# A change to a kernel

A Trainium2 kernel in raw Bass. Each change is traced through the code before it is run; then its result is given, and at the end why.

## The inputs

The reference program's inputs, by name, type and shape:

~~~text
x: float32 [32, 128, 1024]
ctx_4096: float32 [32, 128, 1024]
L0_xattn_Wq: float32 [64, 128]
L0_xattn_bq: float32 [64]
L0_xattn_Wk: float32 [64, 128]
L0_xattn_bk: float32 [64]
L0_xattn_Wv: float32 [128, 128]
L0_xattn_bv: float32 [128]
L0_ffn_weight: float32 [1024, 1024]
L0_ffn_bias: float32 [1024]
L0_ffn_gate_w: float32 [8, 1024]
L0_ffn_in_channel_scale: float32 [8, 1024]
L0_ffn_out_channel_scale: float32 [8, 1024]
L1_xattn_Wq: float32 [1024, 1024]
L1_xattn_bq: float32 [1024]
L1_xattn_Wk: float32 [1024, 1024]
L1_xattn_bk: float32 [1024]
L1_ffn_A: float32 [8, 16, 1024]
L1_ffn_B: float32 [8, 1024, 16]
L1_ffn_Wr: float32 [8, 1024]
L1_ffn_br: float32 [8]
~~~

## The kernel

This version passes the check below. Parts that the changes do not touch are left out, as marked.

~~~python
from contextlib import ExitStack
import concourse.bass as bass
from concourse import mybir
F32 = mybir.dt.float32
F32R = mybir.dt.float32r
ALU = mybir.AluOpType
ACT = mybir.ActivationFunctionType
AX_X = mybir.AxisListType.X
P = 128
HALF = 512
EPS = 1e-5
class Steps:
    def __init__(self, sem, per):
        self.sem, self.per = sem, per
# ... lines 15 to 22 left out
def build(nc, x, ctx_, wq0, bq0, wk0, bk0, wv0, bv0, w_ffn, b_ffn, gate, ics, ocs,
          wq1, bq1, wk1, bk1, a1, b1, wr1, br1, out):
    NB, S, D = x.shape
    DQK = wq0.shape[0]
# ... lines 27 to 29 left out
    T = D // P
    SCALE1 = float(D) ** -0.5
    LORA = 2.0 * E
    TS = T // 2
    assert S == P and HR == P and 2 * DQK == P and D == 2 * HALF
    top = ExitStack()
    with top:
        def sb(name, shape, dt=F32, stack=top):
            return stack.enter_context(nc.sbuf_tensor(name, shape, dt))
        def sem(name, stack=top):
            return stack.enter_context(nc.semaphore(name))
# ... lines 41 to 43 left out
        wqkT = sb("wqkT", [P, P])
# ... lines 45 to 58 left out
        with ExitStack() as before:
            ics_f = sb("ics_f", [96, D], F32, before)
            ocs_f = sb("ocs_f", [96, D], F32, before)
        ics3 = sb("ics3", [96, D], F32R)
        ocs3 = sb("ocs3", [96, D], F32R)
# ... lines 64 to 77 stand in the diff
        lowT = sb("lowT", [P, T, HR + E])
# ... lines 79 to 81 left out
        with ExitStack() as shared_memory:
            c_in = sb("c_in", [P, D], F32, shared_memory)
            xn = sb("xn", [P, D], F32, shared_memory)
        y_hi = sb("y_hi", [P, T, P], F32R)
        y_lo = sb("y_lo", [P, T, P], F32R)
        c_loaded = sem("c_loaded")
        xn_loaded = sem("xn_loaded")
        with ExitStack() as tmp:
# ... lines 90 to 98 left out
            STAGES = 4
            m_stage = sb("m_stage", [P, STAGES, HALF], F32R, tmp)
            bias_cols = sb("bias_cols", [P, 2 * T], F32, tmp)
            scale_hi = bias_rows[64:96, :]
            bank = [tmp.enter_context(nc.psum_tensor(f"setup{i}", [P, HALF], F32)) for i in range(8)]
# ... lines 104 to 124 left out
            m_hi_made = sem("m_hi_made", tmp)
# ... lines 126 to 130 left out
            m_stored = [sem(f"m_stored{i}", tmp) for i in range(STAGES)]
            f_order = list(range(TS, T)) + list(range(TS))
# ... lines 133 to 141 left out
            def columns(i):
                return slice((i % 2) * HALF, (i % 2 + 1) * HALF)
            def key_columns(ft):
                return slice((ft % TS) * P, (ft % TS + 1) * P)
            with nc.Block() as block:
                @block.sync
                def _(sp):
# ... lines 149 to 153 left out
                    for i in range(2):
                        sp.dma_start(wk_nat_late[:, i * TS:(i + 1) * TS, :],
                                     wk1[i * HALF:(i + 1) * HALF, 0:HALF].rearrange("(t p) f -> p t f", p=P)).then_inc(wk_late_in[i], 16)
# ... lines 157 to 168 left out
                    sp.dma_start(c_in[:, :], ctx_[0]).then_inc(c_loaded, 16)
                    sp.dma_start(xn[:, :], x[0]).then_inc(xn_loaded, 16)
                    for dst, src in ((bqk_col[0:DQK, :], bq0.unsqueeze(1)), (bqk_col[DQK:P, :], bk0.unsqueeze(1)),
                                     (bv_col[:, :], bv0.unsqueeze(1)), (br_rows[:, :], br1.partition_broadcast(P))):
# ... lines 173 to 181 stand in the diff
                        if (kind, i) == ("b", 1):
                            sp.wait_ge(scales_split, 6)
                            sp.dma_start(bias_rows[:, :], b_ffn.partition_broadcast(P)).then_inc(bias_rows_in, 16)
                        if (kind, i) == ("sign", T - 1):
# ... lines 186 to 192 stand in the diff
                def _(pool):
# ... lines 194 to 206 left out
                def _(act):
                    for t in range(T):
                        act.wait_ge(rows_in[t], 2 * 16)
                        nc.scalar.activation(wq_hi[:, t, :], wq_nat[:, t, :], ACT.Identity).then_inc(wq_hi_made, 1)
# ... lines 211 to 228 left out
                def _(dve):
# ... lines 230 to 272 left out
                    for n, (kind, i) in enumerate(groups):
# ... lines 274 to 288 left out
                        elif kind == "b":
                            turned = s[:, :].rearrange("q (t p) -> q t p", t=4)
                            hi, lo = (b[:, :].rearrange("q (p t) -> q t p", t=T)[:, 4 * i:4 * i + 4, :] for b in (bT_hi, bT_lo))
                            nc.vector.tensor_copy(hi, turned).then_inc(b_hi_made, 1)
                            dve.wait_ge(b_hi_made, i + 1)
                            last = nc.vector.tensor_tensor(lo, turned, hi.bitcast(F32), ALU.subtract)
                        elif kind == "bk_col":
                            nc.vector.tensor_copy(key_bias[:, :], s[:, 0:T])
                            last = nc.vector.tensor_copy(bqbk[:, :], s[:, T:T + 1])
# ... lines 298 to 304 stand in the diff
                            last = nc.vector.tensor_copy(query_bias[:, columns(i)], s[:, :])
                        last.then_inc(copied, 1)
                @block.tensor
                def _(pe):
                    mm = nc.tensor.matmul
# ... lines 310 to 402 left out
        q_hl = sb("q_hl", [P, D], F32R)
# ... lines 404 to 419 stand in the diff
        res = sb("res", [P, D])
        xnT = sb("xnT", [P, T, P])
        den_wide = xnT[:, 0:2, :].rearrange("p t c -> p (t c)")
# ... lines 423 to 450 left out
        def psum(name, shape):
            return top.enter_context(nc.psum_tensor(name, shape, F32))
        scores = [psum(f"scores{i}", [P, D]) for i in range(2)]
        acc = psum("acc", [P, D])
        shared = [psum(f"shared{i}", [P, HALF]) for i in range(2)]
# ... lines 456 to 461 left out
        normed = [sem(f"normed{i}") for i in range(4)]
        cT_done = sem("cT_done")
        qk_done = sem("qk_done")
# ... lines 465 to 467 left out
        kw_unit_done = sem("kw_unit_done")
        m_loaded = [sem(f"m_loaded{i}") for i in range(SLOTS)]
# ... lines 470 to 472 left out
        den_done = sem("den_done")
# ... lines 474 to 480 stand in the diff
        route_done = sem("route_done")
# ... lines 482 to 485 left out
        sc1_done = sem("sc1_done")
# ... lines 487 to 491 left out
        cT_hi_ready = sem("cT_hi_ready")
        cT_lo_ready = sem("cT_lo_ready")
# ... lines 494 to 500 left out
        kw_ready = sem("kw_ready")
# ... lines 502 to 505 left out
        p_summed = sem("p_summed")
# ... lines 507 to 513 stand in the diff
        biased = sem("biased")
# ... lines 515 to 540 left out
        TURN_NORM, TURN_EVICT, TURN_SOFT = 40, 4, 8
# ... lines 542 to 547 stand in the diff
            if isinstance(b, int):
# ... lines 549 to 566 stand in the diff
                        sp.dma_start(c_val[:, :], ctx_[c]).then_inc(val_loaded, 16)
# ... lines 568 to 587 stand in the diff
                        sp.dma_start(q_m[DQK:P, :].bitcast(F32), q_hl[0:DQK, :].bitcast(F32)).then_inc(doubled, 16)
                        sp.wait_ge(k_hi_ready, nth(2, b, 2))
                        sp.dma_start(k_hh[0:DQK, :].bitcast(F32), k_hh[DQK:P, :].bitcast(F32)).then_inc(doubled, 16)
# ... lines 591 to 597 stand in the diff
                iterations(sp, body)
                sp.wait_ge(stored, 16 * NB)
            @block.gpsimd
            def _(pool):
# ... lines 602 to 607 left out
                def norm_scale(i, b):
                    pool.wait_ge(var_ready[i], nth(1, b, 1))
                    pool.wait_ge(normed[i], nth(2, b - 1, 2) if i == 3 else nth(1, b - 1, 1))
                    pool_norm[i].begin(b)
# ... lines 612 to 618 stand in the diff
                        pool.wait_ge(out_ready, nth(2, c - 1, 2))
                        nc.gpsimd.tensor_tensor(res[:, :], x1[:, :], bias_rows[:, :], ALU.add).then_inc(biased, 1)
                    if chain:
                        norm_scale(2, c)
                    if prepare:
                        norm_scale(0, b)
                    if prepare and not attend:
                        constants()
                    if chain:
                        norm_scale(3, c)
                    if attend:
                        norm_scale(1, a)
                iterations(pool, body)
            @block.scalar
            def _(act):
                def normalize(i, b, to, src, columns=slice(0, D)):
                    act.wait_ge(shift_ready[i], nth(1, b, 1))
                    nc.scalar.activation(to[:, columns], src[:, columns], ACT.Identity, bias=shift[i][:, :],
                                         scale=rstd[i][:, :]).then_inc(normed[i], 1)
                def normalize_half(i, b, h, to, src):
                    act.wait_ge(shift_ready[i], nth(1, b, 1))
                    nc.scalar.activation(to[:, half(h)], src[:, half(h)], ACT.Identity, bias=shift[i][:, :],
                                         scale=rstd[i][:, :]).then_inc(normed[i], 1)
                def first_rows(c, banks):
                    act.wait_ge(xnT_done[1], nth(2, c, 1))
                    nc.scalar.activation(tile4(xnT, 0), banks[0], ACT.Identity).then_inc(xnT_a_ready[1], 1)
                    act.wait_ge(xnT_done[1], nth(2, c, 2))
                    nc.scalar.activation(tile4(xnT, 1), banks[1], ACT.Identity).then_inc(xnT_b_ready[1], 1)
                def evict_den(a, h):
                    act.wait_ge(den_turned, nth(2, a, h + 1))
                    act.wait_ge(x1_ready, nth(2, a - 1, 2))
                    nc.scalar.activation(den_rows[:, half(h)], scores[1][:, half(h)], ACT.Identity).then_inc(den_rows_ready, 1)
# ... lines 651 to 657 stand in the diff
                        normalize(1, c, xn_1, x1)
                        act.wait_ge(low_done, nth(1, c - 1, 1))
                        first_rows(c, (shared[0][:, :], shared[1][:, :]))
                    if chain:
                        act.wait_ge(gate_done, nth(1, c, 1))
                        nc.scalar.activation(gate_parts[:, :], shared[0][:, 0:P], ACT.Identity).then_inc(gate_parts_ready, 1)
                        act.wait_ge(r_max_ready, nth(1, c, 1))
                        nc.scalar.activation(r_exp[0][:, :], shared[0][:, P:P + E], ACT.Exp, bias=r_max[0][:, :],
                                             accum_out=r_sum[0][:, :]).then_inc(r_exp_ready, 1)
                        act.wait_ge(routeT_done, nth(1, c, 1))
# ... lines 668 to 676 stand in the diff
                            act.wait_ge(ffn_done, nth(2, c - 1, 2))
                            nc.scalar.activation(tile4(y_hi, h), tile4(xnT, h), ACT.Identity).then_inc(y_hi_ready, 1)
                    if chain:
                        for h in range(2):
                            act.wait_ge(oscale_done, nth(2, c, h + 1))
# ... lines 682 to 689 stand in the diff
                        if attend:
# ... lines 691 to 693 left out
                            nc.scalar.activation(prob[s % 2][:, :], scores[s % 2][:, :], ACT.Exp).then_inc(exp_ready, 1)
# ... lines 695 to 700 stand in the diff
                            nc.scalar.activation(p_hi[s % 2][:, :], prob[s % 2][:, :], ACT.Identity).then_inc(p_hi_ready, 1)
                        if chain and s == 3:
                            act.wait_ge(x2_ready, nth(2, c, 2))
                            normalize(2, c, xn_2, res, slice(0, D) if attend else half(0))
                        if chain and s == 6:
                            act_chain.begin(c)
                            act.wait_ge(s_max_ready, nth(1, c, 1))
                            act_chain.chain(act, nc.scalar.activation(r_bias[:, :], r_max[1][:, :], ACT.Identity, scale=SCALE1))
                            act_chain.end()
# ... lines 710 to 721 stand in the diff
                            nc.scalar.activation(q_hl[0:DQK, half(h)], scores[0][0:DQK, half(h)], ACT.Identity,
                                                 bias=bqk_col[0:DQK, :]).then_inc(q_hi_ready, 1)
                            nc.scalar.activation(k_hh[DQK:P, half(h)], scores[0][DQK:P, half(h)], ACT.Identity,
# ... lines 725 to 736 stand in the diff
# ... lines 737 to 744 left out
                    if chain:
                        act.wait_ge(sc1_done, nth(1, c, 1))
                        transposed_half(3, c)
                    if attend and not prepare:
                        act.wait_ge(xnT_done[3], nth(2, c, 2))
                        nc.scalar.activation(tile4(xnT, 1), shared[1][:, :], ACT.Identity).then_inc(xnT_b_ready[3], 1)
# ... lines 751 to 770 left out
            def _(dve):
# ... lines 772 to 809 left out
                def x1_half(a, h):
                    dve.wait_ge(den_rows_ready, nth(2, a, h + 1))
                    dve_attend.chain(dve, nc.vector.tensor_tensor(den_rows[:, half(h)], acc[:, half(h)], den_rows[:, half(h)], ALU.mult))
                    nc.vector.scalar_tensor_tensor(x1[:, half(h)], den_rows[:, half(h)], bv_col[:, :], x1[:, half(h)],
                                                   ALU.add, ALU.add).then_inc(x1_ready, 1)
                def y_remainder(c, h):
                    dve.wait_ge(y_hi_ready, nth(2, c, h + 1))
                    dve.wait_ge(ffn_done, nth(2, c - 1, 2))
                    nc.vector.tensor_tensor(tile4(y_lo, h), tile4(xnT, h), tile4(y_hi, h).bitcast(F32),
                                            ALU.subtract).then_inc(y_lo_ready, 1)
                def results(c, products):
                    dve.wait_ge(stored, nth(16, c - 1, 16))
                    dve.wait_ge(lora_scale_ready, nth(1, c, 1))
                    for h in range(2):
# ... lines 824 to 841 stand in the diff
# ... lines 842 to 896 left out
                    for s in range(T):
# ... lines 898 to 924 left out
                        if prepare and s == 3:
                            dve.wait_ge(xn_loaded, nth(16, b, 16))
                            dve_prepare.begin(b)
                            statistics(dve_prepare, 0, b, xn)
                            dve_prepare.end()
                        if chain and s == 4:
# ... lines 931 to 938 stand in the diff
                    if chain:
                        for h in (1, 0):
                            dve.wait_ge(att_done, nth(2, c, 2 - h))
                            nc.vector.scalar_tensor_tensor(res[:, half(h)], shared[h][:, :], r_inv[1][:, :], res[:, half(h)],
                                                           ALU.mult, ALU.add).then_inc(x3_ready, 1)
# ... lines 944 to 952 left out
                    if prepare:
                        for h in range(2):
# ... lines 955 to 957 left out
                            nc.vector.scalar_tensor_tensor(q_hl[DQK:P, half(h)], scores[0][0:DQK, half(h)], bqk_col[0:DQK, :],
                                                           q_hl[0:DQK, half(h)].bitcast(F32), ALU.add,
# ... lines 960 to 970 stand in the diff
# ... lines 971 to 1018 left out
            def _(pe):
                mm = nc.tensor.matmul
# ... lines 1021 to 1023 left out
                def transposes(h, src, semaphore, bank=None):
                    bank = shared[h][:, :] if bank is None else bank
                    for j in range(4):
                        t = 4 * h + j
                        last = nc.tensor.transpose(bank[:, j * P:(j + 1) * P], src[:, t * P:(t + 1) * P], ident[:, :])
                    last.then_inc(semaphore, 1)
# ... lines 1030 to 1034 left out
                def query_scores(a, t):
# ... lines 1036 to 1042 left out
                        pe.wait_ge(row_max, nth(8, a, t - 1))
# ... lines 1044 to 1061 stand in the diff
                def feed_forward(h, fs):
                    for f in fs:
                        mm(shared[h][:, :], y_hi[:, f, :], signT[:, f, half(h)], start=f == 0, stop=False)
                        last = mm(shared[h][:, :], y_lo[:, f, :], signT[:, f, half(h)], start=False, stop=f == T - 1)
# ... lines 1066 to 1094 left out
                def out_products(c, banks):
                    pe.wait_ge(lowT_hi_ready, nth(1, c, 1))
                    mm(banks[0], lowT_hi[:, :], bT_hi[:, half(0)], start=True, stop=False)
                    mm(banks[0], lowT_hi[:, :], bT_lo[:, half(0)], start=False, stop=False)
                    pe.wait_ge(lowT_lo_ready, nth(1, c, 1))
                    mm(banks[0], lowT_lo[:, :], bT_hi[:, half(0)], start=False, stop=True).then_inc(out_done, 1)
# ... lines 1101 to 1108 stand in the diff
                            query_scores(a, t)
                        if chain and attend and t == 1:
                            pe.wait_ge(normed[1], nth(1, c, 1))
                            for h in range(2):
# ... lines 1113 to 1119 stand in the diff
                                if r == 1:
# ... lines 1121 to 1143 left out
                            keep_busy(TURN_SOFT)
# ... lines 1145 to 1156 stand in the diff
                        pe.wait_ge(row_max, nth(8, a, 8))
                        nc.tensor.transpose(scores[0][0:T, 0:P], neg_max[:, :], ident[:, :]).then_inc(max_turned, 1)
# ... lines 1159 to 1178 left out
                    for s in range(T):
                        if attend and s + 2 < T:
                            key_scores(a, s + 2)
                        if chain and s == 3:
                            pe.wait_ge(normed[2], nth(1, c, 1))
# ... lines 1184 to 1187 left out
                        if chain and s == 4:
# ... lines 1189 to 1223 stand in the diff
                            for p, first in ((p_sum, True), (prob[1], False)):
                                for g in range(4):
# ... lines 1226 to 1235 stand in the diff
                        if attend:
# ... lines 1237 to 1249 left out
                    if chain:
                        for h in range(2):
                            if last_chain and h == 1:
# ... lines 1253 to 1259 stand in the diff
                        values(0, a)
# ... lines 1261 to 1263 left out
                    if chain:
                        pe.wait_ge(xnT_a_ready[3], nth(1, c, 1))
                        for f in range(T):
                            if f == TS:
                                pe.wait_ge(xnT_b_ready[3], nth(1, c, 1))
# ... lines 1269 to 1275 stand in the diff
                        keep_busy(TURN_SOFT)
                        pe.wait_ge(den_rows_ready, nth(2, a, 2))
                        pe.wait_ge(normed[1], nth(1, a, 1))
                        transposes(0, xn_1, xnT_done[1], scores[1][:, half(0)])
                        pe.wait_ge(other_half, 1)
                        transposes(1, xn_1, xnT_done[1], scores[1][:, half(1)])
                    if chain:
# ... lines 1283 to 1289 stand in the diff
_INS = ['x', 'ctx_4096', 'L0_xattn_Wq', 'L0_xattn_bq', 'L0_xattn_Wk', 'L0_xattn_bk', 'L0_xattn_Wv', 'L0_xattn_bv',
# ... lines 1291 to 1306 left out
~~~

## The check

Each version is built for the chip and then run in the instruction-level simulator with its race detector on. The run must end, and the outputs must be finite and agree with the reference within bounds. A version can fail by a data race, a semaphore race, a deadlock, NaN or inf, wrong values, a read of memory that it has not written, or a refusal by the build. The simulator fills memory that was never written with NaN and refuses most reads of bytes that still belong to an earlier tile.

## Change 1, to the kernel above

~~~diff
--- before.py
+++ after.py
@@ -64,14 +64,21 @@
         bias_rows = sb("bias_rows", [P, D])
         with ExitStack() as before:
             wk_hi = sb("wk_hi", [P, T, T, P], F32R, before)
-        m_hi = sb("m_hi", [P, T, D], F32R)
-        with ExitStack() as before:
-            wk_nat_late = sb("wk_nat_late", [P, T, HALF], F32, before)
-        with ExitStack() as before:
-            wk_lo_late = sb("wk_lo_late", [P, T, HALF], F32R, before)
+        with ExitStack() as whole:
+            m_hi = sb("m_hi", [P, T, D], F32R, whole)
+            with ExitStack() as before:
+                wk_nat_late = sb("wk_nat_late", [P, T, HALF], F32, before)
+            with ExitStack() as before:
+                wk_lo_late = sb("wk_lo_late", [P, T, HALF], F32R, before)
         SLOTS = 8
-        m_ring = sb("m_ring", [P, SLOTS, HALF], F32R)
-        m_low = nc.dram_tensor("m_low", [2 * T, P, HALF], F32, kind="Internal").ap()
+        UNITS = 16
+        m_ring = sb("m_ring", [P, SLOTS, 2, 2, P], F32R)
+        cT_hi = sb("cT_hi", [P, T, 2, P], F32R)
+        cT_lo = sb("cT_lo", [P, T, 2, P], F32R)
+        kwT = sb("kwT", [P, T, 2, P])
+        kw_first = sb("kw_first", [P, TS, 2, P])
+        c_odd = sb("c_odd", [P, D])
+        m_units = nc.dram_tensor("m_units", [2, TS, TS, P, 2, 2, P], F32, kind="Internal").ap()
         key_bias = sb("key_bias", [P, T])
         query_bias = sb("query_bias", [P, D])
         bqbk = sb("bqbk", [P, 1])
@@ -173,9 +180,15 @@
                         sp.dma_start(dst, src).then_inc(small_in, 16)
                     for n, (kind, i) in enumerate(groups):
                         if kind == "m":
+                            g = f_order[i // 2]
+                            sp.wait_ge(m_hi_made, i + 1)
+                            sp.dma_start(m_units[i % 2, :, g // 2, :, 0, g % 2, :].rearrange("f p c -> p f c"),
+                                         m_hi[:, g, columns(i)].rearrange("p (f c) -> p f c", f=TS).bitcast(F32)
+                                         ).then_inc(m_stored[i % STAGES], 16)
                             sp.wait_ge(copied, evicted_by_dve(n + 1))
-                            sp.dma_start(m_low[(i % 2) * T + f_order[i // 2]],
-                                         m_stage[:, i % STAGES, :].bitcast(F32)).then_inc(m_stored[i % STAGES], 16)
+                            sp.dma_start(m_units[i % 2, :, g // 2, :, 1, g % 2, :].rearrange("f p c -> p f c"),
+                                         m_stage[:, i % STAGES, :].rearrange("p (f c) -> p f c", f=TS).bitcast(F32)
+                                         ).then_inc(m_stored[i % STAGES], 16)
                         if (kind, i) == ("m", T - 1):
                             sp.wait_ge(filled, T)
                             sp.dma_start(wf_nat[:, :, :], w_ffn[0:HALF, :].rearrange("(t p) h -> p t h", p=P)).then_inc(wf_in, 16)
@@ -186,7 +199,7 @@
                             sp.wait_ge(filled, n + 1)
                             sp.dma_start(wf_nat[:, :, :], w_ffn[HALF:D, :].rearrange("(t p) h -> p t h", p=P)).then_inc(wf_in, 16)
                     for s in range(STAGES):
-                        sp.wait_ge(m_stored[s], 16 * 2 * T // STAGES)
+                        sp.wait_ge(m_stored[s], 32 * 2 * T // STAGES)
                     sp.wait_ge(bias_rows_in, 16)
                     sp.wait_ge(small_in, 9 * 16)
                 @block.gpsimd
@@ -298,7 +311,7 @@
                         elif kind == "m":
                             dve.wait_ge(m_hi_made, i + 1)
                             if i >= STAGES:
-                                dve.wait_ge(m_stored[i % STAGES], 16 * (i // STAGES))
+                                dve.wait_ge(m_stored[i % STAGES], 32 * (i // STAGES))
                             last = nc.vector.tensor_tensor(m_stage[:, i % STAGES, :], s[:, :],
                                                            m_hi[:, f_order[i // 2], columns(i)].bitcast(F32), ALU.subtract)
                         else:
@@ -404,16 +417,12 @@
         q_m = sb("q_m", [P, D], F32R)
         k_hh = sb("k_hh", [P, D], F32R)
         k_l1 = sb("k_l1", [P, D], F32R)
-        cT_hi = sb("cT_hi", [P, T, P], F32R)
-        cT_lo = sb("cT_lo", [P, T, P], F32R)
         neg_max = sb("neg_max", [P, T])
         prob = [sb(f"prob{i}", [P, D]) for i in range(2)]
         p_hi = [sb(f"p_hi{i}", [P, D], F32R) for i in range(2)]
         p_lo = [sb(f"p_lo{i}", [P, D], F32R) for i in range(2)]
         p_sum = sb("p_sum", [P, D])
         x1 = sb("x1", [P, D])
-        kw = x1
-        kwT = sb("kwT", [P, T, P])
         den_inv = sb("den_inv", [P, T])
         den_rows = prob[0]
         unread = prob[1]
@@ -474,7 +483,8 @@
         den_wide_ready = sem("den_wide_ready")
         den_cols_done = sem("den_cols_done")
         den_turned = sem("den_turned")
-        kwT_done = sem("kwT_done")
+        kw_moved = sem("kw_moved")
+        c_odd_loaded = sem("c_odd_loaded")
         xnT_done = [None] + [sem(f"xnT_done{i}") for i in (1, 2, 3)]
         gate_done = sem("gate_done")
         gate_parts_ready = sem("gate_parts_ready")
@@ -507,7 +517,6 @@
         den_inv_ready = sem("den_inv_ready")
         den_rows_ready = sem("den_rows_ready")
         x1_ready = sem("x1_ready")
-        kwT_ready = sem("kwT_ready")
         key_col_ready = sem("key_col_ready")
         xnT_a_ready = [None] + [sem(f"xnT_a_ready{i}") for i in (1, 2, 3)]
         xnT_b_ready = [None] + [sem(f"xnT_b_ready{i}") for i in (1, 2, 3)]
@@ -542,6 +551,12 @@
         KW_UNITS = (4, 5, 6, 7, 10, 11, 13, 14, 16)
         def half(h):
             return slice(h * HALF, (h + 1) * HALF)
+        def of_pair(buf, j, h):
+            return buf[:, 4 * h:4 * h + 4, j, :]
+        def bank4(bank):
+            return bank[:, :].rearrange("p (t c) -> p t c", t=4)
+        def turned_contexts(k, n):
+            return 2 * k + n
         def tile4(buf, h):
             return buf[:, 4 * h:4 * h + 4, :].rearrange("p t c -> p (t c)")
         def nth(per, b, n):
@@ -549,18 +564,21 @@
                 return max(0, per * min(b, NB - 1) + n)
             return b * per + n
         def iterations(engine, body):
-            for k in range(3):
-                body(k, True, k >= 1, k >= 2)
-            with engine.Fori(3, NB) as k:
-                body(k, True, True, True)
-            body(NB, False, True, True)
-            body(NB + 1, False, False, True)
+            for k in range(4):
+                body(k, k % 2, True, k >= 1, k >= 2)
+            with engine.Fori(4, NB - 1, 2) as k:
+                body(k, 0, True, True, True)
+                body(k + 1, 1, True, True, True)
+            body(NB, 0, False, True, True)
+            body(NB + 1, 1, False, False, True)
         with nc.Block() as block:
             @block.sync
             def _(sp):
-                def low_unit(u):
-                    sp.dma_start(m_ring[:, u % SLOTS, :].bitcast(F32), m_low[u]).then_inc(m_loaded[u % SLOTS], 16)
-                def body(k, prepare, attend, chain):
+                def key_unit(part, u):
+                    sp.dma_start(m_ring[:, u % SLOTS, :, :, :].rearrange("p e g c -> p (e g c)").bitcast(F32),
+                                 m_units[part, u // TS, u % TS].rearrange("p e g c -> p (e g c)")
+                                 ).then_inc(m_loaded[u % SLOTS], 16)
+                def body(k, odd, prepare, attend, chain):
                     b, a, c = k, k - 1, k - 2
                     if chain:
                         sp.wait_ge(att_done, nth(2, c - 1, 2))
@@ -568,20 +586,30 @@
                     if attend:
                         for u in range(12, 16):
                             sp.wait_ge(kw_unit_done, nth(16, a, u - SLOTS + 1))
-                            low_unit(u)
+                            key_unit(1 - odd, u)
+                    if prepare and not odd:
+                        sp.wait_ge(qk_done, nth(2, b - 1, 2))
+                        sp.dma_start(c_odd[:, :], ctx_[b + 1]).then_inc(c_odd_loaded, 16)
                     if prepare:
                         for u in range(SLOTS):
                             if attend:
                                 sp.wait_ge(kw_unit_done, nth(16, a, u + SLOTS + 1))
-                            low_unit(u)
+                            key_unit(odd, u)
                     if prepare and attend:
                         sp.wait_ge(ffn_done, nth(2, c, 2))
-                        sp.wait_ge(cT_done, nth(2, b - 1, 2))
-                        sp.dma_start(c_in[:, :], ctx_[b]).then_inc(c_loaded, 16)
+                        if not odd:
+                            sp.wait_ge(cT_done, turned_contexts(b, 0))
+                            sp.dma_start(c_in[:, :], ctx_[b]).then_inc(c_loaded, 16)
                         sp.wait_ge(v_done, nth(2, b - 1, 2))
                         sp.dma_start(xn[:, :], x[b]).then_inc(xn_loaded, 16)
-                    if attend:
-                        sp.wait_ge(kwT_done, nth(2, a, 2))
+                    if attend and odd:
+                        sp.wait_ge(kw_ready, nth(2, a, 2))
+                        sp.wait_ge(sc1_done, nth(1, c, 1))
+                        sp.dma_start(kwT[:, 0:TS, :, :].rearrange("p f j s -> p (f j s)"),
+                                     kw_first[:, :, :, :].rearrange("p f j s -> p (f j s)")).then_inc(kw_moved, 16)
+                    if attend:
+                        sp.wait_ge(biased, nth(1, c, 1))
+                        sp.wait_ge(normed[1], nth(1, c, 1))
                         sp.dma_start(x1[:, :], x[a]).then_inc(x1_loaded, 16)
                     if prepare:
                         sp.wait_ge(q_hi_ready, nth(2, b, 2))
@@ -591,7 +619,7 @@
                     if prepare:
                         for u in range(8, 12):
                             sp.wait_ge(kw_unit_done, nth(16, b, u - SLOTS + 1))
-                            low_unit(u)
+                            key_unit(odd, u)
                     if chain:
                         sp.wait_ge(out_ready, nth(2, c, 2))
                         sp.dma_start(out[c], result[:, :]).then_inc(stored, 16)
@@ -612,7 +640,7 @@
                     pool_norm[i].chain(pool, nc.gpsimd.tensor_tensor(rstd[i][:, :], var_eps[i][:, :], minus_half[:, :], ALU.pow))
                     nc.gpsimd.tensor_tensor(shift[i][:, :], neg_mean[i][:, :], rstd[i][:, :], ALU.mult).then_inc(shift_ready[i], 1)
                     pool_norm[i].end()
-                def body(k, prepare, attend, chain):
+                def body(k, odd, prepare, attend, chain):
                     b, a, c = k, k - 1, k - 2
                     if chain:
                         pool.wait_ge(x1_ready, nth(2, c, 2))
@@ -651,7 +679,22 @@
                 def transposed_half(i, c):
                     act.wait_ge(xnT_done[i], nth(2, c, 1))
                     nc.scalar.activation(tile4(xnT, 0), shared[0][:, :], ACT.Identity).then_inc(xnT_a_ready[i], 1)
-                def body(k, prepare, attend, chain):
+                def turned_keys(a, odd, h):
+                    act.wait_ge(kw_unit_done, nth(16, a, 8 * h + 8))
+                    if odd:
+                        act.wait_ge(sc1_done, nth(1, a - 2, 1))
+                    else:
+                        act.wait_ge(kw_moved, nth(8, a, 0))
+                    for f in range(2 * h, 2 * h + 2):
+                        to = kwT[:, TS + f, :, :] if odd else kw_first[:, f, :, :]
+                        last = nc.scalar.activation(to.rearrange("p j s -> p (j s)"), acc[:, f * 2 * P:(f + 1) * 2 * P], ACT.Identity,
+                                                    bias=key_bias[:, TS * odd + f:TS * odd + f + 1])
+                    last.then_inc(kw_ready, 1)
+                def context_rounded(k, j, h, n):
+                    act.wait_ge(cT_done, turned_contexts(k, n))
+                    act.wait_ge(kw_unit_done, nth(16, k - 1, 16))
+                    nc.scalar.activation(of_pair(cT_hi, j, h), bank4(shared[h]), ACT.Identity).then_inc(cT_hi_ready, 1)
+                def body(k, odd, prepare, attend, chain):
                     b, a, c = k, k - 1, k - 2
                     if chain and attend:
                         act.wait_ge(xnT_done[3], nth(2, c - 1, 2))
@@ -668,9 +711,7 @@
                         act.wait_ge(oscale_done, nth(2, c - 1, 2))
                         nc.scalar.activation(route3T[:, :], shared[1][0:96, 0:P], ACT.Identity).then_inc(routeT_ready, 1)
                     if attend:
-                        act.wait_ge(kw_unit_done, nth(16, a, 8))
-                        act.wait_ge(biased, nth(1, a - 1, 1))
-                        nc.scalar.activation(kw[:, half(0)], acc[:, half(0)], ACT.Identity).then_inc(kw_ready, 1)
+                        turned_keys(a, 1 - odd, 0)
                     if chain:
                         for h in range(2):
                             act.wait_ge(y_ready, nth(2, c, h + 1))
@@ -682,8 +723,7 @@
                             act.wait_ge(stored, nth(16, c - 1, 16))
                             nc.scalar.activation(oscale[:, half(h)], shared[h][:, :], ACT.Identity).then_inc(oscale_ready, 1)
                     if attend:
-                        act.wait_ge(kw_unit_done, nth(16, a, 16))
-                        nc.scalar.activation(kw[:, half(1)], acc[:, half(1)], ACT.Identity).then_inc(kw_ready, 1)
+                        turned_keys(a, 1 - odd, 1)
                     for s in range(T):
                         if chain and s == 1:
                             act.wait_ge(key_col_ready, nth(1, c, 1))
@@ -695,6 +735,8 @@
                         if chain and s == 4:
                             act.wait_ge(y_lo_ready, nth(2, c, 2))
                             transposed_half(2, c)
+                        if chain and prepare and not odd and s == 6:
+                            context_rounded(k, 1, 1, 1)
                         if attend:
                             act.wait_ge(exp_ready, nth(8, a, s + 1))
                             act.wait_ge(pv_done, nth(8, a, s - 1))
@@ -710,12 +752,15 @@
                             act.wait_ge(attnT_done, nth(1, c - 1, 1))
                             nc.scalar.activation(attn[:, :], shared[0][:, 0:P], ACT.Exp, bias=r_bias[:, :], scale=SCALE1,
                                                  accum_out=r_sum[1][:, :]).then_inc(attn_ready, 1)
-                        if prepare and attend and s == 6:
+                        if prepare and attend and s == 6 and (odd or not chain):
                             normalize(0, b, xn, xn)
                         if chain and s == 6:
                             act.wait_ge(attnT_done, nth(1, c, 1))
                             act.wait_ge(att_done, nth(2, c - 1, 2))
                             nc.scalar.activation(attnT[:, :], shared[1][:, 0:P], ACT.Identity).then_inc(attnT_ready, 1)
+                        if chain and prepare and not odd and s == 6:
+                            context_rounded(k, 1, 0, 2)
+                            normalize(0, b, xn, xn)
                     if prepare:
                         for h in range(2):
                             act.wait_ge(qk_done, nth(2, b, h + 1))
@@ -725,12 +770,12 @@
                                                  bias=bqk_col[DQK:P, :]).then_inc(k_hi_ready, 1)
                     if prepare and not attend:
                         normalize(0, b, xn, xn)
-                    if prepare:
-                        act.wait_ge(cT_done, nth(2, b, 1))
-                        act.wait_ge(kw_unit_done, nth(16, b - 1, 16))
-                        nc.scalar.activation(tile4(cT_hi, 0), shared[0][:, :], ACT.Identity).then_inc(cT_hi_ready, 1)
-                        act.wait_ge(cT_done, nth(2, b, 2))
-                        nc.scalar.activation(tile4(cT_hi, 1), shared[1][:, :], ACT.Identity).then_inc(cT_hi_ready, 1)
+                    if prepare and not attend:
+                        context_rounded(k, 1, 1, 1)
+                        context_rounded(k, 1, 0, 2)
+                    if prepare and not odd:
+                        context_rounded(k, 0, 0, 3)
+                        context_rounded(k, 0, 1, 4)
                     if attend and not prepare:
                         evict_den(a, 0)
                         evict_den(a, 1)
@@ -824,18 +869,16 @@
                         dve.wait_ge(out_done, nth(2, c, h + 1))
                         nc.vector.scalar_tensor_tensor(result[:, half(h)], products[h], r_inv[2][:, :], res[:, half(h)],
                                                        ALU.mult, ALU.add).then_inc(out_ready, 1)
-                def keys_turned(a, h):
-                    dve.wait_ge(sc1_done, nth(1, a - 1, 1))
-                    dve.wait_ge(kwT_done, nth(2, a, 2 - h))
-                    nc.vector.tensor_tensor(kwT[:, 4 * h:4 * h + 4, :], shared[h][:, :].rearrange("p (t c) -> p t c", t=4),
-                                            key_bias[:, 4 * h:4 * h + 4].unsqueeze(2).to_broadcast([P, 4, P]),
-                                            ALU.add).then_inc(kwT_ready, 1)
+                def context_remainder(k, j, h, n):
+                    dve.wait_ge(cT_hi_ready, turned_contexts(k, n))
+                    nc.vector.tensor_tensor(of_pair(cT_lo, j, h), bank4(shared[h]), of_pair(cT_hi, j, h).bitcast(F32),
+                                            ALU.subtract).then_inc(cT_lo_ready, 1)
                 def half_of_x2(c, h):
                     dve.wait_ge(ffn_done, nth(2, c, h + 1))
                     dve.wait_ge(oscale_ready, nth(2, c, h + 1))
                     dve_chain.chain(dve, nc.vector.tensor_tensor(oscale[:, half(h)], shared[h][:, :], oscale[:, half(h)], ALU.mult))
                     nc.vector.tensor_tensor(res[:, half(h)], res[:, half(h)], oscale[:, half(h)], ALU.add).then_inc(x2_ready, 1)
-                def body(k, prepare, attend, chain):
+                def body(k, odd, prepare, attend, chain):
                     b, a, c = k, k - 1, k - 2
                     if chain:
                         dve_chain.begin(c)
@@ -931,8 +974,8 @@
                             dve.wait_ge(sc1_done, nth(1, c, 1))
                             nc.vector.tensor_reduce(r_max[1][:, :], shared[0][:, 0:P], AX_X, ALU.max,
                                                     negate=True).then_inc(s_max_ready, 1)
-                        if attend and s in (4, 6):
-                            keys_turned(a, (6 - s) // 2)
+                        if chain and prepare and not odd and s in (5, 6):
+                            context_remainder(k, 1, 6 - s, s - 4)
                         if chain and s == 6:
                             dve.wait_ge(attn_ready, nth(1, c, 1))
                             dve_chain.chain(dve, nc.vector.reciprocal(r_inv[1][:, :], r_sum[1][:, :]))
@@ -960,11 +1003,12 @@
                                                            ALU.subtract).then_inc(q_ready, 1)
                     if attend and not prepare:
                         denominators_inverse(a)
-                    if prepare:
-                        for h in range(2):
-                            dve.wait_ge(cT_hi_ready, nth(2, b, h + 1))
-                            nc.vector.tensor_tensor(tile4(cT_lo, h), shared[h][:, :], tile4(cT_hi, h).bitcast(F32),
-                                                    ALU.subtract).then_inc(cT_lo_ready, 1)
+                    if prepare and not attend:
+                        context_remainder(k, 1, 1, 1)
+                        context_remainder(k, 1, 0, 2)
+                    if prepare and not odd:
+                        context_remainder(k, 0, 0, 3)
+                        context_remainder(k, 0, 1, 4)
                     if attend:
                         dve.wait_ge(pv_done, nth(8, a, 8))
                         dve.wait_ge(x1_loaded, nth(16, a, 16))
@@ -1044,18 +1088,23 @@
                     for h in range(2):
                         last = mm(scores[t % 2][:, half(h)], q_hl[:, t * P:(t + 1) * P], k_hh[:, half(h)], start=True, stop=True)
                     last.then_inc(maxscores_done, 1)
-                def keys_through_queries(a, units):
+                def keys_through_queries(a, odd, units):
                     for u in units:
-                        h, f = u // T, u % T
+                        f = u // TS
                         if u == 0:
                             pe.wait_ge(x1_ready, nth(2, a - 1, 2))
-                            pe.wait_ge(cT_hi_ready, nth(2, a, 2))
-                            pe.wait_ge(cT_lo_ready, nth(2, a, 2))
-                        mm(acc[:, half(h)], cT_hi[:, f, :], m_hi[:, f, half(h)], start=f == 0, stop=False)
-                        mm(acc[:, half(h)], cT_lo[:, f, :], m_hi[:, f, half(h)], start=False, stop=False)
+                            pe.wait_ge(cT_hi_ready, turned_contexts(a - odd, 4))
+                            pe.wait_ge(cT_lo_ready, turned_contexts(a - odd, 4))
                         pe.wait_ge(m_loaded[u % SLOTS], nth(32, a, 16 * (u // SLOTS + 1)))
-                        mm(acc[:, half(h)], cT_hi[:, f, :], m_ring[:, u % SLOTS, :], start=False,
-                           stop=f == T - 1).then_inc(kw_unit_done, 1)
+                        to = acc[:, f * 2 * P:(f + 1) * 2 * P]
+                        for j in range(2):
+                            g = 2 * (u % TS) + j
+                            hi, lo = m_ring[:, u % SLOTS, 0, j, :], m_ring[:, u % SLOTS, 1, j, :]
+                            rows_hi, rows_lo = (rows[:, g, :, :].rearrange("p j s -> p (j s)") for rows in (cT_hi, cT_lo))
+                            mm(to, hi, rows_hi, start=g == 0, stop=False)
+                            mm(to, hi, rows_lo, start=False, stop=False)
+                            last = mm(to, lo, rows_hi, start=False, stop=g == T - 1)
+                        last.then_inc(kw_unit_done, 1)
                 def out_scale(c, h):
                     pe.wait_ge(y_ready, nth(2, c, h + 1))
                     mm(shared[h][:, :], route3T[:, :], ocs3[:, half(h)], start=True, stop=True).then_inc(oscale_done, 1)
@@ -1101,8 +1150,9 @@
                     mm(banks[1], lowT_hi[:, :], bT_hi[:, half(1)], start=True, stop=False)
                     mm(banks[1], lowT_hi[:, :], bT_lo[:, half(1)], start=False, stop=False)
                     mm(banks[1], lowT_lo[:, :], bT_hi[:, half(1)], start=False, stop=True).then_inc(out_done, 1)
-                def body(k, prepare, attend, chain):
+                def body(k, odd, prepare, attend, chain):
                     b, a, c = k, k - 1, k - 2
+                    ahead = chain and prepare and not odd
                     last_chain = chain and not attend
                     for t in range(T):
                         if attend:
@@ -1113,7 +1163,7 @@
                                 pe.wait_ge(out_ready, nth(2, c - 1, h + 1))
                                 transposes(h, xn_1, xnT_done[1])
                         if attend and t == 2:
-                            keys_through_queries(a, range(KW_UNITS[2], KW_UNITS[3]))
+                            keys_through_queries(a, 1 - odd, range(KW_UNITS[2], KW_UNITS[3]))
                         if chain and t == 2:
                             pe.wait_ge(xnT_a_ready[1], nth(1, c, 1))
                             for r in range(2):
@@ -1145,12 +1195,12 @@
                         if chain and t == 6:
                             out_scale(c, 0)
                         if attend and t == 3:
-                            keys_through_queries(a, range(KW_UNITS[3], KW_UNITS[3] + 1))
+                            keys_through_queries(a, 1 - odd, range(KW_UNITS[3], KW_UNITS[3] + 1))
                         if chain and t == 3:
                             pe.wait_ge(gate_parts_ready, nth(1, c, 1))
                             mm(shared[0][:, P:P + E], gate_parts[:, :], fold[:, :], start=True, stop=True).then_inc(route_done, 1)
                         if attend and t != 2:
-                            keys_through_queries(a, range(KW_UNITS[t] + (t == 3), KW_UNITS[t + 1]))
+                            keys_through_queries(a, 1 - odd, range(KW_UNITS[t] + (t == 3), KW_UNITS[t + 1]))
                         if chain and t == 6:
                             out_scale(c, 1)
                     if attend:
@@ -1189,35 +1239,43 @@
                             if last_chain:
                                 keep_busy(TURN_EVICT)
                             pe.wait_ge(xnT_a_ready[2], nth(1, c, 1))
-                            pe.wait_ge(kwT_ready, nth(2, c, 2))
+                            if not odd:
+                                pe.wait_ge(kw_moved, nth(8, c, 16))
                             pe.wait_ge(key_col_ready, nth(1, c, 1))
                             for f in range(T):
                                 if f == TS:
                                     pe.wait_ge(xnT_b_ready[2], nth(1, c, 1))
-                                mm(shared[0][:, 0:P], xnT[:, f, :], kwT[:, f, :], start=f == 0, stop=False)
+                                mm(shared[0][:, 0:P], xnT[:, f, :], kwT[:, f, odd, :], start=f == 0, stop=False)
                             mm(shared[0][:, 0:P], key_col[:, :].to_broadcast([P, P]), ident[:, :], start=False,
                                stop=True).then_inc(sc1_done, 1)
-                        if attend and s == 4:
-                            transposes(1, kw, kwT_done)
+                        if ahead and s == 4:
+                            pe.wait_ge(c_odd_loaded, nth(8, b, 16))
+                            transposes(1, c_odd, cT_done)
                         if chain and s == 6:
                             if last_chain:
                                 keep_busy(TURN_SOFT)
                             pe.wait_ge(attn_ready, nth(1, c, 1))
-                            pe.wait_ge(kwT_ready, nth(2, a, 1))
+                            if ahead:
+                                pe.wait_ge(cT_lo_ready, turned_contexts(b, 1))
                             nc.tensor.transpose(shared[1][:, 0:P], attn[:, :], ident[:, :]).then_inc(attnT_done, 1)
-                        if attend and s == 6:
-                            transposes(0, kw, kwT_done)
+                        if ahead and s == 6:
+                            transposes(0, c_odd, cT_done)
                         if chain and s == 7:
                             pe.wait_ge(attnT_ready, nth(1, c, 1))
                             pe.wait_ge(val_loaded, nth(16, c, 16))
                             mm(shared[1][:, :], attnT[:, :], c_val[:, half(1)], start=True, stop=True).then_inc(att_done, 1)
-                            pe.wait_ge(kwT_ready, nth(2, a, 2))
+                            if ahead:
+                                pe.wait_ge(cT_lo_ready, turned_contexts(b, 2))
                             mm(shared[0][:, :], attnT[:, :], c_val[:, half(0)], start=True, stop=True).then_inc(att_done, 1)
                         if prepare and s == 7:
-                            pe.wait_ge(c_loaded, nth(16, b, 16))
+                            if odd:
+                                pe.wait_ge(c_odd_loaded, nth(8, b, 8))
+                            else:
+                                pe.wait_ge(c_loaded, nth(8, b, 16))
                             pe.wait_ge(exp_ready, nth(8, a, 7))
                             for h in range(2):
-                                mm(scores[0][:, half(h)], wqkT[:, :], c_in[:, half(h)], start=True, stop=True).then_inc(qk_done, 1)
+                                mm(scores[0][:, half(h)], wqkT[:, :], (c_odd if odd else c_in)[:, half(h)],
+                                   start=True, stop=True).then_inc(qk_done, 1)
                         if attend and s == 7:
                             pe.wait_ge(p_summed, nth(6, a, 6))
                             pe.wait_ge(exp_ready, nth(8, a, 8))
@@ -1226,10 +1284,15 @@
                                     last = mm(scores[1][32 * g:32 * g + 32, 0:2 * P], ones[:, :], p[:, g * 2 * P:(g + 1) * 2 * P],
                                               start=first, stop=not first, tile_position=(0, 32 * g))
                             last.then_inc(den_done, 1)
-                        if prepare and s == 7:
+                        if prepare and not attend and s == 7:
+                            pe.wait_ge(c_odd_loaded, 16)
+                            transposes(1, c_odd, cT_done)
+                            transposes(0, c_odd, cT_done)
+                        if prepare and not odd and s == 7:
                             pe.wait_ge(x3_ready, nth(2, c, 2))
-                            pe.wait_ge(kwT_ready, nth(2, a, 2))
                             for h in range(2):
+                                if not attend:
+                                    pe.wait_ge(cT_lo_ready, 2 - h)
                                 transposes(h, c_in, cT_done)
                         if attend and s == 7 and prepare:
                             denominator_columns(a)
@@ -1253,7 +1316,8 @@
                                 pe.wait_ge(other_half, 3)
                             else:
                                 pe.wait_ge(normed[3], nth(2, c, h + 1))
-                            pe.wait_ge(cT_lo_ready, nth(2, b, h + 1))
+                            if prepare and not odd:
+                                pe.wait_ge(cT_lo_ready, turned_contexts(b, 3 + h))
                             transposes(h, xn_3, xnT_done[3])
                     if prepare:
                         pe.wait_ge(normed[0], nth(1, b, 1))
@@ -1269,7 +1333,7 @@
                             last = mm(shared[0][:, 0:HR + E], xnT[:, f, :], lowT[:, f, :], start=f == 0, stop=f == T - 1)
                         last.then_inc(low_done, 1)
                     if prepare:
-                        keys_through_queries(b, range(0, 3))
+                        keys_through_queries(b, odd, range(0, 3))
                     if last_chain:
                         keep_busy(TURN_SOFT)
                     if attend and not prepare:
@@ -1283,7 +1347,7 @@
                         pe.wait_ge(low_ready, nth(1, c, 1))
                         nc.tensor.transpose(shared[1][:, 0:P], low[:, :], ident[:, :]).then_inc(lowT_done, 1)
                     if prepare:
-                        keys_through_queries(b, range(3, KW_UNITS[0]))
+                        keys_through_queries(b, odd, range(3, KW_UNITS[0]))
                     if chain and not (attend and not prepare):
                         out_products(c, (shared[0][:, :], shared[1][:, :]))
                 iterations(pe, body)
~~~

### Trace

1. Hunks in order.
   - Allocation: `m_hi` becomes temporary (`whole`). `m_ring` is reshaped to [P,8,2,2,P]. `cT_hi`, `cT_lo` and `kwT` gain a pair axis. `kw_first`, `c_odd` and DRAM `m_units` are new.
   - Setup sync: each "m" group now issues two stores, both incrementing `m_stored[i % STAGES]`. The final wait becomes `32 * 2 * T // STAGES`.
   - Setup vector: the reuse wait becomes `32 * (i // STAGES)`.
   - Main buffers and semaphores: `kw`, `kwT_done` and `kwT_ready` go; `kw_moved` and `c_odd_loaded` come.
   - Helpers: `iterations` passes a parity and unrolls by two. `key_unit` replaces `low_unit`.
   - Main sync: loads of `c_odd`, `c_in` on even trips, the `kw_first` to `kwT` copy, and a new guard on the `x1` load.
   - Scalar: `turned_keys`, `context_rounded`. Vector: `context_remainder` replaces `keys_turned`.
   - Tensor: `keys_through_queries` makes transposed keys in `acc`. Context transposes and waits are rearranged.

2. Space. `m_hi` held T*D*4 = 32 KiB. `m_ring` 16 KiB, `cT_hi` 8 KiB and `cT_lo` 8 KiB fill it. `kwT` 8, `kw_first` 4 and `c_odd` 4 take the 16 KiB where `wk_nat_late` lay. The three buffers removed later free 12 KiB. The footprint does not grow. The new tenants are first written in the second Block, and setup ends by waiting for all stores: per semaphore 4 values of i times 32 = 128, and `32 * 16 // 4` is 128. Closed.

3. DRAM layout. Both stores put g at `[g//2]` and `[g%2]`, e = 0 for high and 1 for remainder, with f and column from `columns(i)`. The reader takes `m_units[part, u // TS, u % TS]` and uses g = 2*(u%4)+j. Unit 5 is f=1, g=2,3. These match, and each product contracts over feature block g, giving [key feature, (j s)]. Values agree.

4. Setup store counts. Can the wait `dve.wait_ge(m_stored[i % STAGES], 32 * (i // STAGES))` be met by the wrong stores? Take i=4, semaphore 0, threshold 32. The required increments are high(0) and stage(0), 16 each. Sync in group i=4 runs `sp.wait_ge(m_hi_made, i + 1)`, i.e. 5, then issues high(4) with `.then_inc(m_stored[i % STAGES], 16)`, again semaphore 0. Only after that does it wait on `copied` for group 4.

5. Is high(4) ordered after the vector wait? Vector runs `dve.wait_ge(m_hi_made, i + 1)` and then the wait for 32. Sync waits for the same `m_hi_made` value 5. Nothing on sync's path to high(4) comes after vector's wait; the `copied` waits already passed cover only earlier groups. So high(4) may be in flight while vector waits.

6. Can queue order rescue it? stage(0) is issued before high(4) on the same queue. The Trainium skill's DMA page says completion is not FIFO per issuing engine, and that two DMAs in flight sharing one semaphore can let a wait pass before the first has landed. So high(0) + high(4) = 32, or partial increments of stage(0) topped up by high(4), can meet the wait. Vector then overwrites `m_stage[:, 0, :]` while stage(0) may still read it. The same holds at i=5..9 and i=12..15. For i=8 the threshold is 64: three earlier stores plus high(8) make 64 with stage(4) outstanding.

7. Did the old count have this? Each semaphore then received only stage(i), issued after `copied`, which follows vector's wait for i. The increment was therefore behind the wait. The new high store is not behind it. The fault stands.

8. Main ring. Slots 0..3 are refilled for units 8..11 at `nth(16, b, u - 7)` = 16b+1..4, met by units 0..3 at the end of the trip. Units 12..15 wait for 16a+5..8, made in the next trip's t loop. `m_loaded` waits are 32a+16 and 32a+32. Closed.

9. Parity counts. `c_odd_loaded`: b=0 gives 16, b=1 waits 8+8=16, b=2 waits 32. `c_loaded`: setup gives 16, b=2 waits 32. `cT_done`: four per pair, so `turned_contexts(2, 0)` = 4. `kw_moved`: trip 1 gives 16, c=0 waits 16, c=2 waits 32, and a=2 waits 16 before rewriting `kw_first`. With NB even, `Fori(4, NB - 1, 2)` ends with trip NB-1. Closed.

10. `kwT` reuse. The copy at trip 3 waits `sc1_done` >= nth(1,1,1) = 2, so batch 1's score has read it. The upper half at a=3 waits nth(1,1,1) = 2 also. The tensor read at s=4 waits `xnT_a_ready[2]`, incremented by scalar after `turned_keys`; the PSUM page gives ScalarE as strict FIFO. Closed.

11. Accumulation in `acc`. f=0 and f=1 share a bank, and a start clears the bits of the whole bank, but f=0 stops at g=7 before f=1 starts. Its data stay. Closed.

12. `shared` banks on even trips. At s=4 tensor has waited `xnT_b_ready[2]` before filling `shared[1]`. The attention transpose waits `cT_lo_ready` n=1, and the write of `shared[0]` at s=7 waits n=2. Vector at s=5 waits for scalar's s=6 rounding, which needs the s=4 transpose. No printed line closes a cycle; scalar's waits before `exp` are left out.

13. `x1` load. It waits `biased` and `normed[1]` for c, the printed readers of the old contents. Closed.

14. Weighing. The main loop's counts and layouts hold. The setup fault comes first in time and is structural: an increment of `m_stored` that is unordered with a wait on it. The overwrite of a staged block follows only when stage(0) is late, while the ambiguous wait exists on every schedule. The forecast is a semaphore race on `m_stored[0]` at i=4. What remains doubtful is whether the detector credits same-queue DMAs with an order.

Verdict before the run: it fails with a semaphore race (chance of passing: 23 in 100).

### Result

The version failed with a semaphore race.

~~~text
SemaphoreRace: SP (I-109) increments semaphore 137:m_stored0 from 32 to 48 and is not ordered after DVE (I-453)'s wait for it >= 32, which can be met by SP (I-93) (incremented it to 16), SP (I-95) (incremented it to 32) and also by SP (I-95) (incremented it to 32) and this update: on hardware the wait may pass after either.
~~~

## Trying a fix

Steps 4 and 5 found it. SP I-93 and I-95 are high(0) and stage(0), and I-109 is high(4), which is unordered with DVE I-453's wait for 32. Waiting on `copied` before the high store orders both stores of every "m" group, and needs no new semaphore.

~~~diff
--- before.py
+++ after.py
@@ -183,8 +183,8 @@
                             g = f_order[i // 2]
                             sp.wait_ge(m_hi_made, i + 1)
+                            sp.wait_ge(copied, evicted_by_dve(n + 1))
                             sp.dma_start(m_units[i % 2, :, g // 2, :, 0, g % 2, :].rearrange("f p c -> p f c"),
                                          m_hi[:, g, columns(i)].rearrange("p (f c) -> p f c", f=TS).bitcast(F32)
                                          ).then_inc(m_stored[i % STAGES], 16)
-                            sp.wait_ge(copied, evicted_by_dve(n + 1))
                             sp.dma_start(m_units[i % 2, :, g // 2, :, 1, g % 2, :].rearrange("f p c -> p f c"),
                                          m_stage[:, i % STAGES, :].rearrange("p (f c) -> p f c", f=TS).bitcast(F32)
~~~

Both stores of group i now follow DVE's `copied` increment, hence its wait on `m_stored[i % STAGES]`. Before that wait exactly `2 * (i // STAGES)` stores, 16 each, can count, so thresholds 32, 64 and 96 need all of them; 128 at the end is unchanged. DVE never waits for a store of its own group, so no cycle arises. The main loop, unreached so far, is the larger risk: scalar's waits before `exp` are left out. Chance of passing: 71 in 100.

The patched version passed the check.

The run confirms that both stores of a group now come after Vector's wait, and that the main loop and its waits before `exp`, left out of the print, pass this check; the patched version was not run on a chip. The patch cures the fault. It gives up the overlap of the high store with Vector's subtraction. The try takes it that `evicted_by_dve`, which is left out, counts the current group; the result agrees.

## Why change 1 failed

The deciding rule comes from the message: an update that a wait does not count and that is not ordered after it must not be able to help meet it. An update ordered after the increments that the wait counts would also be safe; high(4) is ordered after neither. Before the change each "m" group had one store, issued after `sp.wait_ge(copied, evicted_by_dve(n + 1))`, and that wait protected the count.

The Trainium skill's DMA page supports harm on the chip: engines finish independently, and a later DMA's early increments can fill the count. `m_stage[:, 0, :]` could then be overwritten while stage(0) still reads it (not run).

The trace in hindsight. The forecast was right. Steps 4 and 5 decided it. Step 6 pairs "high(0) + high(4) = 32", but on a chip an engine's increment lands after that engine's earlier writes, so the partial top-up that step 6 also names is the stronger route to harm. The result settles step 14's doubt: the message lets stage(0) and high(4) meet the wait without high(0), so the order of the shared sync queue does not save it. In that pair the staged block has already been read; the overwrite needs part of stage(0) outstanding. Step 12 rested partly on left-out scalar waits. The trace named no second fault, and the patched version's pass shows none.

To carry over. When an update is added to a semaphore, check that it is ordered after each wait that does not count it, or after the increments which that wait counts, as well as that the totals are right.
